# A change to a kernel

A Trainium2 kernel in raw Bass. Each change is traced through the code before it is run; then its result is given, and at the end why.

## The inputs

From the reference program:

~~~python
kernel_name = 'mk_decoder_preln_d2_seqx_r8_9c5384'
~~~

The reference program's inputs, by name, type and shape:

~~~text
x: float32 [16, 56, 256]
ctx_1024: float32 [16, 1500, 128]
L0_attn_Wq: float32 [256, 256]
L0_attn_bq: float32 [256]
L0_attn_Wk: float32 [256, 256]
L0_attn_bk: float32 [256]
L0_attn_Wv: float32 [256, 256]
L0_attn_bv: float32 [256]
L0_attn_Wo: float32 [256, 256]
L0_attn_bo: float32 [256]
L0_attn_alibi_slopes: float32 [16]
L0_xattn_Wq: float32 [256, 2048]
L0_xattn_Wk: float32 [128, 2048]
L0_xattn_Wv: float32 [128, 2048]
L0_xattn_Wo: float32 [2048, 256]
L0_xattn_gq: float32 [128]
L0_xattn_gk: float32 [128]
L0_ffn_factors: float32 [8, 256, 256]
L0_ffn_bias: float32 [256]
L1_attn_W_Q: float32 [256, 256]
L1_attn_W_K: float32 [128, 256]
L1_attn_W_V: float32 [128, 256]
L1_attn_W_O: float32 [256, 256]
L1_xattn_Wq: float32 [256, 256]
L1_xattn_bq: float32 [256]
L1_xattn_Wk: float32 [128, 256]
L1_xattn_bk: float32 [256]
L1_xattn_Wv: float32 [128, 256]
L1_xattn_bv: float32 [256]
L1_xattn_Wkv_dca: float32 [128, 512]
L1_xattn_bkv_dca: float32 [512]
L1_xattn_qn_w: float32 [16]
L1_xattn_qn_b: float32 [16]
L1_xattn_kn_w: float32 [16]
L1_xattn_kn_b: float32 [16]
L1_xattn_kn_dca_w: float32 [16]
L1_xattn_kn_dca_b: float32 [16]
L1_xattn_Wo: float32 [256, 256]
L1_xattn_bo: float32 [256]
L1_ffn_gate_w: float32 [16, 256]
L1_ffn_w1: float32 [16, 64, 256]
L1_ffn_w2: float32 [16, 256, 64]
L1_ffn_w3: float32 [16, 64, 256]
L1_ffn_ws_gate: float32 [256, 256]
L1_ffn_ws_up: float32 [256, 256]
L1_ffn_ws_down: float32 [256, 256]
L1_ffn_shared_gate_w: float32 [1, 256]
~~~

## The kernel

This version passes the check below. Parts that the changes do not touch are left out, as marked.

~~~python
from contextlib import ExitStack
import numpy as np
import concourse.bass as bass
from concourse import mybir
from concourse.alu_op_type import AluOpType as ALU
ACT = mybir.ActivationFunctionType
AX = mybir.AxisListType
F32 = mybir.dt.float32
F32R = mybir.dt.float32r
U32 = mybir.dt.uint32
P = 128
B, S, D = 16, 56, 256
R = 2 * S
NT = B // 2
G = 2
SL = 64
H, HD = 16, 16
HM = 8
KC = D // P
W = HM * S
C = 1500
CD = 128
CR = 125
CT = C // CR
NDCA = 16
XD = 128
E, FI = 16, 64
FA = E * FI + D
EW = FA // FI
CHUNK = 3
# ... lines 31 to 34 left out
LAG, LESS, EXP, PV = 3, 1, 2, 3
Q_BANKS, K_BANKS = (1, 5), (7, 6)
# ... lines 37 to 43 stand in the diff
    def credit(self, eng):
# ... lines 45 to 47 left out
def wait(eng, step, index):
    eng.wait_ge(step.sem, step.done(index))
def rows_in(layer, t):
    return CR if layer == 0 else min(CR, C - NDCA - t * CR)
def at_first(b):
    return isinstance(b, int) and b == 0
# ... lines 54 to 56 left out
        free = CHUNK * (c + 1) + (LAG if X == 0 else 0)
# ... lines 58 to 66 left out
def build(nc, a, out):
    ctx = ExitStack()
    with ctx:
        def sb(name, shape, dt=F32):
            return ctx.enter_context(nc.sbuf_tensor(name, shape, dt))
        def sem(name):
            return ctx.enter_context(nc.semaphore(name))
        by_engine = {"pe": [], "act": [], "dve": [], "pool": [], "sp": []}
        def step(name, n=1):
            s = Step(sem(name), n)
            by_engine[name.split("_")[0]].append(s)
            return s
        PS = ctx.enter_context(nc.psum_tensor("PS", [P, 8, 512], F32))
        x = sb("x", [P, NT, D])
        ident = sb("ident", [P, P])
        ones = sb("ones", [P, P])
        hmask = sb("hmask", [P, HM])
        cosT = sb("cosT", [P, R])
        sinT = sb("sinT", [P, R])
        causal = sb("causal", [P, S])
        rel = sb("rel", [P, S])
        slopes = sb("slopes", [P, H])
        eidx = sb("eidx", [P, E])
        bqk0 = sb("bqk0", [P, 2, KC])
        rows = sb("rows", [P, D])
        w_hi, w_lo = (sb(n, [P, H * XD], F32R) for n in ("w_hi", "w_lo"))
        c_hi, c_lo = (sb(n, [P, C], F32R) for n in ("c_hi", "c_lo"))
        q_hi, q_lo = (sb(n, [P, 2, W], F32R) for n in ("q_hi", "q_lo"))
        b_hi, b_lo = (w[0:1, 2 * D:3 * D] for w in (w_hi, w_lo))
        ones_r = w_hi[0:1, 3 * D:3 * D + P]
        keyT = sb("keyT", [P, 3, KC, CR])
        bk_x1 = sb("bk_x1", [P, D])
        lncol = sb("lncol", [P, 6])
# ... lines 100 to 105 stand in the diff
        lnrs = sb("lnrs", [P, G])
        xn = sb("xn", [P, G, D])
        xT = sb("xT", [P, G, KC, R])
        nhalf = sb("nhalf", [P, 64])
        QREG = B * H * S
        SREG = CT * H * S
        MREG = 4 * H * S + KC * D
# ... lines 113 to 115 left out
        def region(start, size):
            used[start] = 0
            def take(*shape):
                n = int(np.prod(shape))
                at = start + used[start]
                used[start] += n
                assert used[start] <= size, (start, used[start], size)
                v = big[:, at:at + n]
                names = "abcde"[:len(shape)]
                if len(shape) > 1:
                    v = v.rearrange(f"p ({' '.join(names)}) -> p {' '.join(names)}",
                                    **{names[i]: shape[i] for i in range(1, len(shape))})
                return v
            return take
        Q0, S0, M0, C0 = 0, QREG, QREG + SREG, QREG + SREG + MREG
# ... lines 131 to 133 left out
        take = region(Q0, QREG)
# ... lines 135 to 137 left out
        take = region(C0, CREG)
        wq0, wk0, wv0, wo0 = (take(KC, D) for _ in range(4))
        bv0 = take(D)
        take = region(Q0, QREG)
# ... lines 142 to 153 left out
        take = region(S0, SREG)
        factors = take(KC * D, 8)
        take = region(S0, SREG)
        w13 = take(KC, 2, FA)
        w2 = take(FA // P, D)
        wr = take(KC, E + 1)
# ... lines 160 to 167 stand in the diff
        bq_x1 = take(D)
# ... lines 169 to 172 left out
        wk_x1 = take(D)
# ... lines 174 to 178 left out
        take = region(M0, MREG)
        DCA = attention_buffers(region(S0 + KC * D + 2 * D + H * CD, H * D), take, take_c, NDCA)
        take = region(S0, SREG)
# ... lines 182 to 184 left out
        take = region(M0, MREG)
        wo_x0 = take(H, D)
        qn_a = region(S0 + KC * H * XD + 2 * H * CD, H * XD)(H, XD)
        take = region(C0, CREG)
# ... lines 189 to 193 left out
        take = region(Q0, QREG)
        Qall = take(B, 2, W)
        take = region(S0, SREG)
        Sall = take(CT, 2 * W)
        take = region(M0, MREG)
# ... lines 199 to 202 left out
        take = region(M0 + 4 * H * S, KC * D)
        fmix = take(KC, D)
        take = region(C0, CREG)
        sqr = take(2, 512)
        squared = sqr.rearrange("p a n -> p (a n)")[:, 3 * D:4 * D]
        def centred(t):
# ... lines 209 to 214 stand in the diff
        rkr = sb("rkr", [P, 6, H])
        mcol = sb("mcol", [P, 8])
        zcol = sb("zcol", [P, 8])
        mdiag = sb("mdiag", [P, 7, P])
        take = region(M0, MREG)
# ... lines 220 to 226 left out
        sp_w0 = sem("sp_w0")
# ... lines 228 to 233 stand in the diff
        dve_setup = sem("dve_setup")
# ... lines 235 to 256 left out
        act_whi, dve_wlo = sem("act_whi"), sem("dve_wlo")
# ... lines 258 to 261 left out
        pool_d, dve_d, act_p, dve_sum, pe_pv = (
            step("pool_d"), step("dve_d"), step("act_p"), step("dve_sum"), step("pe_pv"))
        pe_mT, dve_mcol, dve_diag, pe_mb, act_mb = (
            step("pe_mT"), step("dve_mcol", 2), step("dve_diag", 2), step("pe_mb", 2), step("act_mb", 2))
        pe_zc, dve_zcol, dve_zdiag, pe_zb, act_rz, act_un, dve_ot = (
            step("pe_zc"), step("dve_zcol"), step("dve_zdiag", 2), step("pe_zb", 2), step("act_rz"), step("act_un"), step("dve_ot"))
        act_ots, pool_ots = step("act_ots"), step("pool_ots")
        sp_wx1, pe_kd, dve_kd, act_kd, pool_kd, pe_kdT = (
            sem("sp_wx1"), sem("pe_kd"), sem("dve_kd"), sem("act_kd"), sem("pool_kd"), sem("pe_kdT"))
        pe_q1, dve_qs, act_q1s, dve_q1ss = step("pe_q1"), step("dve_qs"), step("act_q1s"), step("dve_q1ss")
        pool_q1v, pool_q1r, dve_q1n, pe_q1T = step("pool_q1v"), step("pool_q1r"), step("dve_q1n"), step("pe_q1T")
        act_q1, dve_q1m, dve_kmd, pool_yd = step("act_q1"), step("dve_q1m", 4), step("dve_kmd", 4), step("pool_yd")
# ... lines 274 to 279 stand in the diff
        pe_lg, dve_lg, dve_lm, dve_le, act_le = step("pe_lg"), step("dve_lg"), step("dve_lm"), step("dve_le"), step("act_le", 2)
# ... lines 281 to 286 left out
        def _(sp):
            for s in by_engine["sp"]:
                s.credit(sp)
            sp.dma_start(x[0:R, :, :], a["x"].rearrange("(j r) c -> r j c", r=R)).then_inc(sp_x, 16)
# ... lines 291 to 297 stand in the diff
            for dst, name in ((wq_x0, "wq_x0"), (wkT_x0, "wkT_x0"), (wvT_x0, "wvT_x0"), (wo_x0, "wo_x0"),
                              (wk_x0, "wk_x0"), (gqk, "gqk"), (lncol, "lncol"), (bvcol, "bvcol")):
                sp.dma_start(dst[:], a[name]).then_inc(sp_wx0, 16)
            def context(X):
                def part(b, c):
                    span = slice(c * CHUNK * CR, (c + 1) * CHUNK * CR)
                    sp.dma_start(cxT[:, span], a["ctxT"][b, :, span]).then_inc(sp_cxT[c].sem, 16)
                def part_rows(b, c):
                    span = slice(c * CHUNK * CR, (c + 1) * CHUNK * CR)
                    sp.dma_start(cxn[0:CR, c * CHUNK:(c + 1) * CHUNK, :],
                                 a["ctx"][b, span, :].rearrange("(t r) c -> r t c", r=CR)).then_inc(sp_cxn[c].sem, 16)
                def parts(b):
                    for c in range(CT // CHUNK):
                        wait(sp, act_chi, (X * B + b - 1) * (CT // CHUNK) + c)
                        wait(sp, dve_clo, (X * B + b - 1) * (CT // CHUNK) + c)
                        part(b, c)
                def parts_rows(b):
                    for c in range(CT // CHUNK):
                        wait(sp, pe_pv, (X * B + b - 1) * CT + CHUNK * c + CHUNK - 1)
# ... lines 317 to 329 stand in the diff
            sp.dma_start(factors, a["factors"]).then_inc(sp_fac, 16)
            wait(sp, pe_y, 2 * NT - 1)
            for dst, name in ((wq1, "wq1"), (wk1, "wk1"), (wv1, "wv1"), (wo1, "wo1")):
# ... lines 333 to 344 stand in the diff
            for dst, name in ((w13, "w13"), (w2, "w2"), (wr, "wr")):
                sp.dma_start(dst, a[name]).then_inc(sp_moe, 16)
            wait(sp, dve_x, 7 * NT - 1)
            sp.dma_start(out.rearrange("(j r) c -> r j c", r=R), x[0:R, :, :]).then_inc(sp_out, 16)
            sp.wait_ge(sp_out, 16)
        @block.tensor
        def _(pe):
# ... lines 352 to 361 left out
            def attention(js, U, V, J, ready, wout, row, values, between):
# ... lines 363 to 407 left out
                for g, j in enumerate(js):
                    wait(pe, act_cT, U + j)
                    project(j, J, [V.cT[:, g, k] for k in range(KC)], [wout[:, k, :] for k in range(KC)], row,
                            bank=Y_BANKS[g], banks=2)
            def project(j, J, left, right, row, bank=2, banks=1):
                wait(pe, dve_x, J + j - banks)
                for n, (le, ri) in enumerate(zip(left, right)):
                    ins = pe.matmul(PS[0:R, bank, 0:D], le, ri, start=(n == 0), stop=(row is None and n == len(left) - 1))
                if row is not None:
# ... lines 417 to 423 stand in the diff
                def between():
                    if more:
# ... lines 426 to 457 left out
            def value_output(pairs, wvT, wo, V):
                for n in range(H // 2):
                    wait(pe, act_vo, V + n - 2)
                    for h in range(2):
                        ins = pe.matmul(PS[:, 6 + n % 2, h * D:(h + 1) * D], wvT[0:pairs, 2 * n + h, :], wo[0:pairs, 2 * n + h, :],
                                        start=True, stop=True, skip_group_check=True)
                    ins.then_inc(pe_vo.sem, 1)
            def three_passes(out, left, right, more=False):
                (l_hi, l_lo), (r_hi, r_lo) = left, right
                pe.matmul(out, l_hi, r_hi, start=True, stop=False)
                pe.matmul(out, l_hi, r_lo, start=False, stop=False)
                return pe.matmul(out, l_lo, r_hi, start=False, stop=not more)
# ... lines 470 to 473 left out
            def tile_of(t, n_rows):
                return [c[:, t * CR:t * CR + n_rows] for c in (c_hi, c_lo)]
# ... lines 476 to 482 left out
            def scores(b, t):
                K = b * CT + t
# ... lines 485 to 487 left out
                wait(pe, dve_t, K - 1)
                for m in range(2):
                    ins = three_passes(PS[0:CR, 2 + m, 0:W], tile_of(t, CR), (q_hi[:, m, :], q_lo[:, m, :]))
                ins.then_inc(pe_sx.sem, 1)
# ... lines 492 to 508 stand in the diff
                n_rows = rows_in(1, t)
                wait(pe, act_k1T, b * CT + t)
                wait(pe, act_t, b * CT + t - 1)
                for m in range(2):
# ... lines 513 to 518 stand in the diff
                if t % CHUNK == 0:
                    wait(pe, sp_cxn[t // CHUNK], X * B + b)
                if t == 0:
                    wait(pe, act_un, X * B + b - 1)
                wait(pe, act_p, K)
                for m in range(2):
                    ins = pe.matmul(PS[:, 4 + m, 0:W], cxn[0:n_rows, t, :], Sall[0:n_rows, t, m * W:(m + 1) * W],
                                    start=(t == 0), stop=(t == CT - 1))
                ins.then_inc(pe_pv.sem, 1)
# ... lines 528 to 539 left out
            def sum_columns(u):
                wait(pe, dve_sum, u * CT + CT - 1)
                for q in range(7):
                    ins = pe.matmul(PS[:, 7, 4 * CR + q:4 * CR + q + 1], Zs[0:CR, q * P:(q + 1) * P], ones[0:CR, 0:1],
# ... lines 544 to 550 stand in the diff
                            if X == 0:
                                keys(b, u, 0)
# ... lines 553 to 564 stand in the diff
                        if u == 1 and before:
                            to_all_partitions(dve_diag, u0 - 1, pe_mb)
                        if stage and X == 0 and u < CT:
# ... lines 568 to 583 stand in the diff
                        j = i * G + g
                        wait(pe, act_ots, X * NT + j)
                        wait(pe, pool_ots, X * NT + j)
                        project(j, J, [OTs[:, g, h, :] for h in range(H)], [vo[:, h, :] for h in range(H)], row,
                                bank=2 + g, banks=2)
# ... lines 589 to 682 left out
            norm_T(range(G), 3 * NT)
# ... lines 684 to 692 stand in the diff
                    pe.wait_ge(dve_kd, 3 * n - 2)
# ... lines 694 to 736 left out
# ... lines 737 to 744 stand in the diff
# ... lines 745 to 794 left out
        def _(act):
# ... lines 796 to 842 left out
            def value_output(V):
                for n in range(H // 2):
                    wait(act, pe_vo, V + n)
                    act.copy(vo[:, 2 * n:2 * n + 2, :], PS[:, 6 + n % 2, :].rearrange("p (h d) -> p h d", h=2))\
                       .then_inc(act_vo.sem, 1)
            def squares(b, t, half):
                K = b * CT + t
                for n in (0, 1) if half == 0 else (2, 3):
# ... lines 851 to 855 left out
                    else:
                        wait(act, pool_vek, K - 2)
                        done = b * sum(ACC) + sum(ACC[:t]) + 4 * n
                        for h in range(4):
                            wait(act, act_scrap, done + h - 1)
                            ins = act.activation(scrap[0:CR, :], PS[0:CR, n % 2, h * XD:(h + 1) * XD], ACT.Square,
                                                 accum_out=ssr[0:CR, t % 2, 4 * n + h:4 * n + h + 1])
# ... lines 863 to 887 stand in the diff
                span = slice(c * CHUNK * CR, (c + 1) * CHUNK * CR)
# ... lines 889 to 894 left out
                act.copy(c_hi[:, span], cxT[:, span]).then_inc(act_chi.sem, 1)
            def split_queries(b):
                if not at_first(b):
                    wait(act, pe_sx, b * CT - 1)
                act.copy(q_hi[:, :, :], Qall[:, b]).then_inc(act_qhi.sem, 1)
# ... lines 900 to 913 stand in the diff
                    act.copy(Mb[0:CR, m * W:(m + 1) * W], PS[0:CR, 6 + m, 0:W]).then_inc(act_mb.sem, 1)
            def keep_sums(u):
                wait(act, pe_zb, u)
                wait(act, dve_ot, u - 1)
# ... lines 918 to 926 stand in the diff
                        if stage and u < CT:
# ... lines 928 to 934 stand in the diff
                            probabilities(X, b - 1, 0, XD ** -0.5)
                        if stage and X == 0 and u < CT:
# ... lines 937 to 943 left out
                        if stage and X == 1 and u >= LAG:
# ... lines 945 to 959 stand in the diff
                with act.Fori(0, NT // G) as i:
                    for g in range(G):
                        j = i * G + g
                        wait(act, dve_ot, X * B + B - 1)
                        wait(act, pe_y, (1 if X == 0 else 5) * NT + j - G)
                        act.copy(OTs[:, g, :, 0:S], Qall[:, 2 * j].rearrange("p m (h s) -> p (m h) s", h=HM))\
                           .then_inc(act_ots.sem, 1)
# ... lines 967 to 1016 left out
# ... lines 1017 to 1024 stand in the diff
            act.copy(b_hi, bk_x1[0:1, :]).then_inc(act_whi, 1)
            act.copy(ones_r, ones[0:1, :]).then_inc(act_whi, 1)
            for n in range(2):
                act.wait_ge(dve_kd, 2 * n + 1 if n == 0 else 3)
                act.activation(sq1a[:, n, :], kd[:, n, :], ACT.Square).then_inc(act_kd, 1)
# ... lines 1030 to 1049 left out
                tiles(i, True)
# ... lines 1051 to 1057 stand in the diff
                    if more:
# ... lines 1059 to 1079 left out
        def _(dve):
# ... lines 1081 to 1142 left out
            def add_rows(js, J, banks=(2, 2)):
# ... lines 1144 to 1150 stand in the diff
                              slopes[:, :].unsqueeze(2).broadcast_to([P, H, S]), ALU.mult).then_inc(dve_setup, 1)
# ... lines 1152 to 1225 left out
            def diagonal(col, after, n, done):
                wait(dve, after, n)
                for q in (slice(0, 4), slice(4, 7)):
                    size = q.stop - q.start
                    dve.tensor_tensor(mdiag[:, q, :], ident[:, :].unsqueeze(1).broadcast_to([P, size, P]),
                                      col[:, q].unsqueeze(2).broadcast_to([P, size, P]), ALU.mult).then_inc(done.sem, 1)
# ... lines 1232 to 1237 left out
                wait(dve, dve_mcol, u)
# ... lines 1239 to 1244 stand in the diff
                o = Qall[:, b].rearrange("p m w -> p (m w)")
                dve.tensor_tensor(o, o, rz[:, :], ALU.mult).then_inc(dve_ot.sem, 1)
# ... lines 1247 to 1267 left out
            def less_maximum(X, b, t):
                K = (X * B + b) * CT + t
                n_rows = rows_in(X, t)
                if t == 0:
                    wait(dve, act_mb, X * B + b)
                wait(dve, dve_mxr, K)
# ... lines 1274 to 1290 stand in the diff
                            key_norms(b, u)
# ... lines 1292 to 1295 left out
                        for c in split_now(X, b, u, stage, ahead):
# ... lines 1297 to 1303 stand in the diff
                            running_maximum(X, b, u - LAG)
                        if stage and X == 1 and u > LAG:
# ... lines 1306 to 1325 stand in the diff
            dve.tensor_tensor(w_lo[:, :], wk_x0, w_hi[:, :].bitcast(F32), ALU.subtract).then_inc(dve_wlo, 1)
# ... lines 1327 to 1412 left out
            def centre(v, n, at):
# ... lines 1414 to 1417 left out
                dve.tensor_scalar(mean[:, 0:n], mean[:, 0:n], 1.0 / HD, None, ALU.mult).then_inc(dve_setup, 1)
# ... lines 1419 to 1425 stand in the diff
            centre(bq_x1, H, 13)
            centre(bkv_d[:, 0:D], H, 16)
            centre(bk_x1, H, 19)
# ... lines 1429 to 1434 stand in the diff
                dve.tensor_tensor(kd[:, n, :], PS[:, 1, 0:D], bkv_d[:, 0:D], ALU.add).then_inc(dve_kd, 1)
# ... lines 1436 to 1551 left out
        def _(pool):
# ... lines 1553 to 1602 left out
            def cross_attention(X):
                def iteration(b, stage, before):
# ... lines 1605 to 1611 stand in the diff
                iteration(0, True, False)
# ... lines 1613 to 1615 left out
            def stage_outputs(X):
                with pool.Fori(0, NT // G) as i:
                    for g in range(G):
                        j = i * G + g
                        wait(pool, dve_ot, X * B + B - 1)
                        wait(pool, pe_y, (1 if X == 0 else 5) * NT + j - G)
                        pool.sem_inc(pool_beat, 1)
                        pool.tensor_copy(OTs[:, g, :, S:R], Qall[:, 2 * j + 1].rearrange("p m (h s) -> p (m h) s", h=HM))\
                            .then_inc(pool_ots.sem, 1)
# ... lines 1625 to 1653 left out
            pool.memset(DCA.qT, 0.0).then_inc(pool_init, 1)
            pool.memset(DCA.va, 1.0).then_inc(pool_init, 1)
            for n in range(2):
                pool.wait_ge(dve_kd, 2 * n + 2)
# ... lines 1658 to 1664 stand in the diff
                    wait(pool, pe_v, 2 * NT + i * G - 1)
# ... lines 1666 to 1668 left out
                for g, j in enumerate(js):
# ... lines 1670 to 1677 stand in the diff
    f = {n: np.asarray(t) for n, t in v.items()}
    def chunks(w):
        return np.ascontiguousarray(w.reshape(-1, P, w.shape[1]).transpose(1, 0, 2))
    def column(b):
        return np.ascontiguousarray(b.reshape(-1, P).T)
# ... lines 1683 to 1700 left out
    out.update(
# ... lines 1702 to 1704 left out
        wv1=chunks(f["L1_attn_W_V"].reshape(HD, HM, D).transpose(1, 0, 2).reshape(P, D).T),
# ... lines 1706 to 1719 stand in the diff
# ... lines 1720 to 1723 left out
    row = np.arange(P)
# ... lines 1725 to 1730 left out
    ang = (pos[None, :] * inv[d % half][:, None]).astype(np.float32)
# ... lines 1732 to 1737 stand in the diff
        eidx=np.broadcast_to(np.arange(E, dtype=np.float32), (P, E)),
        cosT=np.cos(ang), sinT=np.sin(ang) * sign[:, None],
# ... lines 1740 to 1753 left out
~~~

## The check

Each version is built for the chip and then run in the instruction-level simulator with its race detector on. The run must end, and the outputs must be finite and agree with the reference within bounds. A version can fail by a data race, a semaphore race, a deadlock, NaN or inf, wrong values, a read of memory that it has not written, or a refusal by the build. The simulator fills memory that was never written with NaN and refuses most reads of bytes that still belong to an earlier tile. The race detector takes semaphore waits and drains, with what follows from them, as order. Queue order serves between TensorE's matmuls and transposes, except in the row-tile case below; on another engine it does not order a compute instruction's write after an earlier compute instruction's read, whatever the distance. It also counts as data races, when nothing orders them, two engines on one PSUM bank and 32-partition quadrant, reads included; two matmuls from different row tiles of one tiling mode into one bank and quadrant; and two Pool instructions in which different Q7 cores both read or both write the same 16 partitions, the cores being counted from each operand's start partition. A wait on an engine's compute instruction covers its earlier compute instructions. Most reads of SBUF or PSUM bytes last written under another tensor's name are refused, padding included.

## Change 1, to the kernel above

~~~diff
--- before.py
+++ after.py
@@ -37,7 +37,9 @@
 V_BANKS = (2, 7)
 PT_BANKS = (5, 6, 0, 1)
 CT_BANKS, Y_BANKS = (0, 5), (2, 7)
-DIFF = (4 * S, 11 * S)
+DIFF = (4 * S, W * 2)
+HV = HD + 1
+QW = 4 * S
 class Step:
     def __init__(self, sem, n=1):
         self.sem, self.n = sem, n
@@ -100,6 +102,7 @@
         bvcol = sb("bvcol", [P, KC])
         gqk = sb("gqk", [P, 2])
         vo = sb("vo", [P, H, D])
+        zsel = sb("zsel", [P, P])
         lnst = sb("lnst", [P, G, 6])
         lnmv = sb("lnmv", [P, G, 2])
         lnve = sb("lnve", [P, G])
@@ -160,8 +163,9 @@
         take = region(S0, SREG)
         wq_x1 = take(KC, D)
         wkv_d = take(2 * D)
-        wvT_x1 = take(H, CD)
-        woh_x1 = take(H, D)
+        wv_x1 = take(D)
+        take(H * CD - D)
+        take(H, D)
         wo_x1 = take(KC, D)
         ydT = take(B * NDCA)
         kTd = take(KC, B * NDCA)
@@ -209,6 +213,20 @@
             return sqr.rearrange("p a n -> p (a n)")[:, (t % 3) * D:(t % 3 + 1) * D]
         cxT = take(C)
         cxn = take(CT, CD)
+        take = region(M0 + 4 * H * S, KC * D)
+        un = take(QW)
+        rzb = take(QW)
+        values_at = region(M0 + 4 * W, 4 * W)(6, H, HV), region(C0 + 1024 + C, CT * CD)(5, H, HV)
+        v_even = vo[:, :, :].rearrange("p h d -> p (h d)")[:, 0:CT * H * HV]\
+            .rearrange("p (t h d) -> p t h d", t=CT, h=H)
+        v_last = xn[:, :, :].rearrange("p g d -> p (g d)")[:, 0:H * HV].rearrange("p (t h d) -> p t h d", t=1, h=H)
+        wop_a = vo[:, :, :].rearrange("p h d -> p (h d)")[:, CT * H * HV:CT * H * HV + 3 * D]\
+            .rearrange("p (r d) -> p r d", r=3)
+        wop_x1 = [wop_a[:, 0], wop_a[:, 1], wop_a[:, 2], bk_x1[:, :]]
+        def value_tile(odd, t):
+            if not odd:
+                return v_even[:, t]
+            return values_at[0][:, t] if t < 6 else values_at[1][:, t - 6] if t < 11 else v_last[:, 0]
         scrap = sb("scrap", [P, XD])
         ssr = sb("ssr", [P, 2, H])
         vek = sb("vek", [P, 2, H])
@@ -228,6 +246,7 @@
         sp_wx0 = sem("sp_wx0")
         sp_fac = sem("sp_fac")
         sp_w1 = sem("sp_w1")
+        sp_wop = sem("sp_wop")
         sp_out = sem("sp_out")
         pool_init = sem("pool_init")
         pe_beat, dve_beat, pool_beat = sem("pe_beat"), sem("dve_beat"), sem("pool_beat")
@@ -274,6 +293,7 @@
         pe_k1, act_k1c, act_k1s, dve_k1ss = step("pe_k1"), step("act_k1c"), step("act_k1s"), step("dve_k1ss")
         pool_k1v, pool_k1r, dve_k1n, pe_k1T, act_k1T = (
             step("pool_k1v"), step("pool_k1r"), step("dve_k1n"), step("pe_k1T"), step("act_k1T"))
+        act_v, pe_zs, dve_zr = step("act_v"), step("pe_zs"), step("dve_zr")
         act_scrap = step("act_scrap")
         act_t = step("act_t")
         sp_moe = sem("sp_moe")
@@ -291,7 +311,7 @@
             for dst, name in ((ident, "ident"), (wq0, "wq0"), (wk0, "wk0"), (wv0, "wv0"), (bqk0, "bqk0")):
                 sp.dma_start(dst[:], a[name]).then_inc(sp_w0, 16)
             sp.dma_start(bv0[:, :], a["bv0"].partition_broadcast(P)).then_inc(sp_w0, 16)
-            for dst, name in ((hmask, "hmask"), (causal, "causal"), (rel, "rel"), (wo0, "wo0"), (cosT, "cosT"), (sinT, "sinT"), (eidx, "eidx")):
+            for dst, name in ((hmask, "hmask"), (causal, "causal"), (rel, "rel"), (zsel, "zsel"), (wo0, "wo0"), (cosT, "cosT"), (sinT, "sinT"), (eidx, "eidx")):
                 sp.dma_start(dst[:], a[name]).then_inc(sp_w0, 16)
             sp.dma_start(rows[0:P:32, :], a["rows"]).then_inc(sp_w0, 16)
             sp.dma_start(slopes[:, :], a["slopes"].partition_broadcast(P)).then_inc(sp_w0, 16)
@@ -317,13 +337,16 @@
                         part_rows(b, c)
                 for c in range(CT // CHUNK):
                     part(0, c)
-                for c in range(CT // CHUNK):
-                    part_rows(0, c)
+                if X == 0:
+                    for c in range(CT // CHUNK):
+                        part_rows(0, c)
                 parts(1)
                 with sp.Fori(1, B - 1) as b:
                     parts(b + 1)
-                    parts_rows(b)
-                parts_rows(B - 1)
+                    if X == 0:
+                        parts_rows(b)
+                if X == 0:
+                    parts_rows(B - 1)
             wait(sp, pe_qt, 4 * NT - 1)
             context(0)
             wait(sp, dve_ot, B - 1)
@@ -333,12 +356,14 @@
                 sp.dma_start(dst, a[name]).then_inc(sp_w1, 16)
             sp.wait_ge(dve_setup, 4)
             for dst, name in ((wq_x1, "wq_x1"), (wkv_d, "wkv_d"), (wo_x1, "wo_x1"), (ydT, "ydT"),
-                              (wk_x1, "wk_x1")):
+                              (wk_x1, "wk_x1"), (wv_x1, "wv_x1")):
                 sp.dma_start(dst, a[name]).then_inc(sp_wx1, 16)
-            sp.dma_start(wvT_x1[0:HD], a["wvT_x1"]).then_inc(sp_wx1, 16)
-            sp.dma_start(woh_x1[0:HD], a["woh_x1"]).then_inc(sp_wx1, 16)
             for dst, name in ((bq_x1, "bq_x1"), (bkv_d, "bkv_d"), (bk_x1, "bk_x1")):
                 sp.dma_start(dst[:, :], a[name].partition_broadcast(P)).then_inc(sp_wx1, 16)
+            sp.dma_start(wop_a, a["wop_x1"][:, 0:3]).then_inc(sp_wop, 16)
+            sp.wait_ge(act_whi, 4)
+            sp.wait_ge(dve_wlo, 2)
+            sp.dma_start(wop_x1[3], a["wop_x1"][:, 3]).then_inc(sp_wop, 16)
             wait(sp, dve_x, 5 * NT - 1)
             context(1)
             wait(sp, dve_ot, 2 * B - 1)
@@ -417,7 +442,7 @@
                     at = slice(32 * row, 32 * row + 1)
                     ins = pe.matmul(PS[0:R, bank, 0:D], ones[at, 0:R], rows[at, :], start=False, stop=True)
                 ins.then_inc(pe_y.sem, 1)
-            pe.wait_ge(sp_w0, 15 * 16)
+            pe.wait_ge(sp_w0, 16 * 16)
             pe.wait_ge(pool_init, 4)
             def tiles(i, more):
                 js = [i * G + g for g in range(G)]
@@ -492,17 +517,19 @@
             def keys_1(b, t):
                 k = b * CT + t
                 context_part(1, b, t)
-                wait(pe, act_k1s, k - 1)
+                wait(pe, act_v, k - 2)
                 n_rows = rows_in(1, t)
-                three_passes(PS[0:n_rows, 0, 0:D], tile_of(t, n_rows), (w_hi[:, 0:D], w_lo[:, 0:D]), more=True)
-                pe.matmul(PS[0:n_rows, 0, 0:D], ones_r[:, 0:n_rows], b_hi, start=False, stop=False)
-                pe.matmul(PS[0:n_rows, 0, 0:D], ones_r[:, 0:n_rows], b_lo, start=False, stop=True).then_inc(pe_k1.sem, 1)
+                bank = t % 2
+                three_passes(PS[0:n_rows, bank, :], tile_of(t, n_rows), (w_hi[:, 0:2 * D], w_lo[:, 0:2 * D]))
+                pe.matmul(PS[0:n_rows, bank, 0:D], ones_r[:, 0:n_rows], b_hi, start=False, stop=True, skip_group_check=True)
+                pe.matmul(PS[0:n_rows, bank, 0:D], ones_r[:, 0:n_rows], b_lo, start=False, stop=True, skip_group_check=True)\
+                    .then_inc(pe_k1.sem, 1)
             def keys_1T(b, t):
                 n_rows = rows_in(1, t)
                 wait(pe, dve_k1n, b * CT + t)
                 wait(pe, act_k1T, b * CT + t - 1)
                 for m in range(KC):
-                    ins = pe.transpose(PS[:, 1, m * CR:m * CR + n_rows],
+                    ins = pe.transpose(PS[:, 5, m * CR:m * CR + n_rows],
                                        centred(t)[0:n_rows, m * P:(m + 1) * P], ident[0:n_rows, 0:n_rows])
                 ins.then_inc(pe_k1T.sem, 1)
             def scores_1(b, t):
@@ -513,6 +540,25 @@
                     ins = pe.matmul(PS[0:n_rows, 2 + m, 0:W], keyT[:, t % 3, m, 0:n_rows], Qall[:, b, m, :],
                                     start=True, stop=True)
                 ins.then_inc(pe_sx.sem, 1)
+            def weighted_values(b, t, odd):
+                K = (B + b) * CT + t
+                n_rows = rows_in(1, t)
+                if t == 0:
+                    wait(pe, act_un, B + b - 1)
+                wait(pe, act_v, b * CT + t)
+                wait(pe, act_p, K)
+                for r in range(4):
+                    for j in range(4):
+                        h = 4 * r + j
+                        ins = pe.matmul(PS[32 * j:32 * j + HV, 4, r * S:(r + 1) * S], value_tile(odd, t)[0:n_rows, h, :],
+                                        Sall[0:n_rows, t, h * S:(h + 1) * S], start=(t == 0 and r == 0),
+                                        stop=(t == CT - 1 and r == 3), skip_group_check=True)
+                ins.then_inc(pe_pv.sem, 1)
+            def sums_to_heads(b):
+                wait(pe, act_un, B + b)
+                wait(pe, act_mb, B + b + 1 if not isinstance(b, int) or b < B - 1 else B + b)
+                wait(pe, dve_zr, b - 1)
+                pe.matmul(PS[:, 6, 0:QW], zsel[:, :], un, start=True, stop=True).then_inc(pe_zs.sem, 1)
             def weighted_context(X, b, t):
                 K = (X * B + b) * CT + t
                 n_rows = rows_in(X, t)
@@ -544,7 +590,7 @@
                                     start=True, stop=True, skip_group_check=True)
                 ins.then_inc(pe_zc.sem, 1)
             def cross_attention(X):
-                def iteration(b, stage, before, sums):
+                def iteration(b, stage, before, sums, odd=0):
                     u0 = X * B + b
                     for u in range(CT + LAG):
                         if stage and u < CT:
@@ -553,12 +599,18 @@
                             else:
                                 keys_1(b, u)
                         if before and PV <= u < CT + PV:
-                            weighted_context(X, b - 1, u - PV)
+                            if X == 0:
+                                weighted_context(X, b - 1, u - PV)
+                            else:
+                                weighted_values(b - 1, u - PV, not odd)
                         if stage and X == 1 and 2 <= u < CT + 2:
                             keys_1T(b, u - 2)
                         if u == 0 and (before or sums):
-                            wait(pe, act_rz, u0 - 3)
-                        if u == 0 and sums:
+                            if X == 0:
+                                wait(pe, act_rz, u0 - 3)
+                            else:
+                                wait(pe, dve_zr, b - 3)
+                        if u == 0 and sums and X == 0:
                             sum_columns(u0 - 2)
                         if u == 0 and before:
                             maxima_T(u0 - 1)
@@ -568,16 +620,23 @@
                             keys(b, u, 1)
                         if u >= LAG and stage:
                             (scores, scores_1)[X](b, u - LAG)
-                        if u == LAG + 2 and sums:
+                        if u == LAG + 2 and sums and X == 0:
                             if before:
                                 wait(pe, act_mb, u0 - 1)
                             to_all_partitions(dve_zdiag, u0 - 2, pe_zb)
-                iteration(0, True, False, False)
-                iteration(1, True, True, False)
-                with pe.Fori(2, B) as b:
-                    iteration(b, True, True, True)
-                iteration(B, False, True, True)
-                iteration(B + 1, False, False, True)
+                        if u == LAG + 2 and sums and X == 1:
+                            sums_to_heads(b - 2)
+                iteration(0, True, False, False, 0)
+                iteration(1, True, True, False, 1)
+                if X == 0:
+                    with pe.Fori(2, B) as b:
+                        iteration(b, True, True, True)
+                else:
+                    with pe.Fori(1, B // 2) as i:
+                        iteration(2 * i, True, True, True, 0)
+                        iteration(2 * i + 1, True, True, True, 1)
+                iteration(B, False, True, True, 0)
+                iteration(B + 1, False, False, True, 1)
             def output_rows(X, J, row):
                 with pe.Fori(0, NT // G) as i:
                     for g in range(G):
@@ -684,9 +743,8 @@
             with pe.Fori(0, NT // G - 1) as i:
                 tiles(i, True)
             tiles(NT // G - 1, False)
-            pe.wait_ge(sp_wx1, 10 * 16)
+            pe.wait_ge(sp_wx1, 9 * 16)
             wait(pe, dve_x, 4 * NT - 1)
-            value_output(HD, wvT_x1, woh_x1, H // 2)
             pe.wait_ge(dve_setup, 13)
             for n in range(2):
                 if n:
@@ -737,8 +795,14 @@
             wait(pe, dve_q1m, NT - 1)
             pe.wait_ge(dve_wlo, 3)
             wait(pe, dve_x, 5 * NT - 1)
+            pe.wait_ge(pool_init, 13)
+            pe.matmul(PS[:, 4, 0:QW], ident[:, :], un, start=True, stop=True)
             cross_attention(1)
-            output_rows(1, 5 * NT, None)
+            pe.wait_ge(sp_wop, 2 * 16)
+            for j in range(NT):
+                wait(pe, dve_ot, B + 2 * j + 1)
+                project(j, 5 * NT, [Qall[:, 2 * j, 0, r * R:(r + 1) * R] for r in range(4)],
+                        wop_x1, None, bank=2 + j % 2, banks=2)
             pe.wait_ge(sp_moe, 3 * 16)
             wait(pe, dve_x, 6 * NT - 1)
             def tiles(i, more):
@@ -863,25 +927,28 @@
                             ins.then_inc(act_scrap.sem, 1)
                         wait(act, act_scrap, done + 3)
                         act.sem_inc(act_sq.sem, 1)
-            def key_squares_1(b, t):
+            def key_squares_1(b, t, odd):
                 n_rows = rows_in(1, t)
+                bank = t % 2
                 wait(act, pe_k1, b * CT + t)
+                wait(act, dve_k1ss, b * CT + t - 1)
+                act.activation(squared[0:n_rows, :], PS[0:n_rows, bank, 0:D], ACT.Square).then_inc(act_k1s.sem, 1)
                 wait(act, pe_k1T, b * CT + t - 3)
-                act.copy(centred(t)[0:n_rows, :], PS[0:n_rows, 0, 0:D]).then_inc(act_k1c.sem, 1)
-                wait(act, dve_k1ss, b * CT + t - 1)
-                act.activation(squared[0:n_rows, :], PS[0:n_rows, 0, 0:D], ACT.Square).then_inc(act_k1s.sem, 1)
+                act.copy(centred(t)[0:n_rows, :], PS[0:n_rows, bank, 0:D]).then_inc(act_k1c.sem, 1)
+                wait(act, pe_pv, (B + b - 2) * CT + t)
+                act.copy(value_tile(odd, t)[0:n_rows, :, 1:HV],
+                         PS[0:n_rows, bank, D:2 * D].rearrange("p (h d) -> p h d", h=H)).then_inc(act_v.sem, 1)
             def keys_T(b, t):
                 n_rows = rows_in(1, t)
                 wait(act, pe_k1T, b * CT + t)
                 wait(act, pe_sx, B * CT + b * CT + t - 3)
-                act.activation(keyT[:, t % 3, :, 0:n_rows], PS[:, 1, 0:KC * CR].rearrange("p (m r) -> p m r", m=KC)[:, :, 0:n_rows],
+                act.activation(keyT[:, t % 3, :, 0:n_rows], PS[:, 5, 0:KC * CR].rearrange("p (m r) -> p m r", m=KC)[:, :, 0:n_rows],
                                ACT.Identity, scale=lncol[:, 2:3], bias=lncol[:, 3:4]).then_inc(act_k1T.sem, 1)
             def keep_scores(b, t):
                 n_rows = rows_in(1, t)
                 K = B * CT + b * CT + t
                 wait(act, pe_sx, K)
                 wait(act, pe_pv, K - CT)
-                wait(act, dve_sum, K - CT)
                 act.copy(Sall[0:n_rows, t, :].rearrange("p (m w) -> p m w", m=2), PS[0:n_rows, 2:4, 0:W])\
                    .then_inc(act_t.sem, 1)
             def split_context(X, b, c):
@@ -900,14 +967,16 @@
             def probabilities(X, b, t, scale):
                 K = (X * B + b) * CT + t
                 n_rows = rows_in(X, t)
-                wait(act, pool_d, K)
+                if X == 0:
+                    wait(act, pool_d, K)
                 wait(act, dve_d, K)
                 p = Sall[0:n_rows, t, :]
                 act.activation(p, p, ACT.Exp, scale=scale).then_inc(act_p.sem, 1)
             def keep_maxima(X, b):
                 u = X * B + b
+                if X == 0 and not at_first(b):
+                    wait(act, pool_d, u * CT - 1)
                 if X == 1 or not at_first(b):
-                    wait(act, pool_d, u * CT - 1)
                     wait(act, dve_d, u * CT - 1)
                 for m in range(2):
                     act.wait_ge(pe_mb.sem, pe_mb.done(u) - 1 + m)
@@ -918,9 +987,13 @@
                 act.copy(rz[:, :].rearrange("p (m w) -> p m w", m=2), PS[:, 6:8, 0:W]).then_inc(act_rz.sem, 1)
             def keep_outputs(X, b):
                 wait(act, pe_pv, (X * B + b) * CT + CT - 1)
-                act.copy(Qall[:, b], PS[:, 4:6, 0:W]).then_inc(act_un.sem, 1)
+                if X == 0:
+                    act.copy(Qall[:, b], PS[:, 4:6, 0:W]).then_inc(act_un.sem, 1)
+                else:
+                    wait(act, dve_ot, B + b - 1)
+                    act.copy(un, PS[:, 4, 0:QW]).then_inc(act_un.sem, 1)
             def cross_attention(X):
-                def iteration(b, stage, before, sums, ahead):
+                def iteration(b, stage, before, sums, ahead, odd=0):
                     for u in range(CT + LAG):
                         if stage and X == 0 and u == 2:
                             split_queries(b)
@@ -928,7 +1001,7 @@
                             if X == 0:
                                 squares(b, u, 0)
                             else:
-                                key_squares_1(b, u)
+                                key_squares_1(b, u, odd)
                         if u == 1 and before:
                             keep_maxima(X, b - 1)
                         if X == 0 and u == EXP and before:
@@ -945,15 +1018,21 @@
                             keep_scores(b, u - LAG)
                         if u == CT + LAG - 1 and before:
                             keep_outputs(X, b - 1)
-                        if u == LAG + 2 and sums:
+                        if u == LAG + 2 and sums and X == 0:
                             keep_sums(X * B + b - 2)
                 for c in range(CT // CHUNK):
                     split_context(X, 0, c)
-                iteration(0, True, False, False, True)
-                iteration(1, True, True, False, True)
-                with act.Fori(2, B - 1) as b:
-                    iteration(b, True, True, True, True)
-                iteration(B - 1, True, True, True, False)
+                iteration(0, True, False, False, True, 0)
+                iteration(1, True, True, False, True, 1)
+                if X == 0:
+                    with act.Fori(2, B - 1) as b:
+                        iteration(b, True, True, True, True)
+                else:
+                    with act.Fori(1, B // 2 - 1) as i:
+                        iteration(2 * i, True, True, True, True, 0)
+                        iteration(2 * i + 1, True, True, True, True, 1)
+                    iteration(B - 2, True, True, True, True, 0)
+                iteration(B - 1, True, True, True, False, 1)
                 iteration(B, False, True, True, False)
                 iteration(B + 1, False, False, True, False)
             def stage_outputs(X):
@@ -1017,8 +1096,8 @@
             with act.Fori(0, NT // G - 1) as i:
                 tiles(i, True)
             tiles(NT // G - 1, False)
-            act.wait_ge(sp_wx1, 10 * 16)
-            value_output(H // 2)
+            act.wait_ge(sp_wx1, 9 * 16)
+            act.copy(w_hi[:, D:2 * D], wv_x1)
             act.wait_ge(dve_setup, 13)
             act.copy(w_hi[:, 0:D], wk_x1).then_inc(act_whi, 1)
             act.wait_ge(dve_setup, 22)
@@ -1051,7 +1130,6 @@
             tiles(NT // G - 1, False)
             wait(act, dve_x, 5 * NT - 1)
             cross_attention(1)
-            stage_outputs(1)
             def tiles(i, more):
                 js = [i * G + g for g in range(G)]
                 def between():
@@ -1144,7 +1222,7 @@
                 for g, j in enumerate(js):
                     wait(dve, pe_y, J + j)
                     dve.tensor_tensor(x[0:R, j, :], x[0:R, j, :], PS[0:R, banks[g], 0:D], ALU.add).then_inc(dve_x.sem, 1)
-            dve.wait_ge(sp_w0, 15 * 16)
+            dve.wait_ge(sp_w0, 16 * 16)
             dve.wait_ge(sp_x, 16)
             dve.wait_ge(pool_init, 4)
             dve.tensor_tensor(abias[:, :, :], rel[:, :].unsqueeze(1).broadcast_to([P, H, S]),
@@ -1239,6 +1317,14 @@
             def reciprocal_sums(u):
                 wait(dve, pe_zc, u)
                 dve.reciprocal(zcol[:, 0:7], PS[:, 7, 4 * CR:4 * CR + 7]).then_inc(dve_zcol.sem, 1)
+            def outputs_1(b, odd):
+                wait(dve, pe_zs, b)
+                dve.reciprocal(rzb, PS[:, 6, 0:QW]).then_inc(dve_zr.sem, 1)
+                wait(dve, dve_zr, b)
+                wait(dve, act_un, B + b)
+                o = Qall[:, b - odd, 0, :].rearrange("p (r z s) -> p r z s", r=4, z=2)[:, :, odd]
+                dve.tensor_tensor(o, un.rearrange("p (r s) -> p r s", r=4), rzb.rearrange("p (r s) -> p r s", r=4), ALU.mult)\
+                   .then_inc(dve_ot.sem, 1)
             def outputs(X, b):
                 wait(dve, act_rz, X * B + b)
                 wait(dve, act_un, X * B + b)
@@ -1274,17 +1360,20 @@
                 s = Sall[0:n_rows, t, 0:DIFF[X]]
                 dve.tensor_tensor(s, s, Mb[0:n_rows, 0:DIFF[X]], ALU.subtract).then_inc(dve_d.sem, 1)
             def cross_attention(X):
-                def iteration(b, stage, before, sums, ahead):
+                def iteration(b, stage, before, sums, ahead, odd=0):
                     u0 = X * B + b
                     for u in range(CT + LAG):
                         if stage and X == 1 and u == 0:
                             key_sums(b, 0)
                         if u == 0 and before:
                             maxima(u0 - 1)
-                        if u == 0 and sums:
+                        if u == 0 and sums and X == 0:
                             reciprocal_sums(u0 - 2)
                         if u == 0 and before:
-                            diagonal(mcol, pe_zb, u0 - 3, dve_diag)
+                            if X == 0:
+                                diagonal(mcol, pe_zb, u0 - 3, dve_diag)
+                            else:
+                                diagonal(mcol, pe_mb, u0 - 2, dve_diag)
                         if stage and X == 0 and u == 2:
                             split_queries(b)
                         if stage and X == 0 and u < CT:
@@ -1297,7 +1386,7 @@
                             split_context(X, *c)
                         if before and 0 <= u - LESS < CT:
                             less_maximum(X, b - 1, u - LESS)
-                        if before and PV <= u < CT + PV:
+                        if X == 0 and before and PV <= u < CT + PV:
                             sum_probabilities(X, b - 1, u - PV)
                         if stage and X == 0 and u >= LAG:
                             scores(b, u - LAG)
@@ -1306,20 +1395,29 @@
                             running_maximum(X, b, u - LAG - 1)
                         if stage and X == 1 and u == CT + LAG - 1:
                             running_maximum(X, b, u - LAG)
-                        if u == LAG + 1 and sums:
+                        if u == LAG + 1 and sums and X == 0:
                             wait(dve, dve_zcol, u0 - 2)
                             diagonal(zcol, pe_mb, u0 - 1 if before else u0 - 2, dve_zdiag)
                         if u == LAG + 3 and sums:
-                            outputs(X, b - 2)
+                            if X == 0:
+                                outputs(X, b - 2)
+                            else:
+                                outputs_1(b - 2, odd)
                 for c in range(CT // CHUNK):
                     split_context(X, 0, c)
                 iteration(0, True, False, False, True)
                 iteration(1, True, True, False, True)
-                with dve.Fori(2, B - 1) as b:
-                    iteration(b, True, True, True, True)
-                iteration(B - 1, True, True, True, False)
-                iteration(B, False, True, True, False)
-                iteration(B + 1, False, False, True, False)
+                if X == 0:
+                    with dve.Fori(2, B - 1) as b:
+                        iteration(b, True, True, True, True)
+                else:
+                    with dve.Fori(1, B // 2 - 1) as i:
+                        iteration(2 * i, True, True, True, True, 0)
+                        iteration(2 * i + 1, True, True, True, True, 1)
+                    iteration(B - 2, True, True, True, True, 0)
+                iteration(B - 1, True, True, True, False, 1)
+                iteration(B, False, True, True, False, 0)
+                iteration(B + 1, False, False, True, False, 1)
             dve.wait_ge(sp_wx0, 8 * 16)
             dve.tensor_scalar(wkT_x0, wkT_x0, gqk[:, 0:1], gqk[:, 1:2], ALU.mult, ALU.mult).then_inc(dve_setup, 1)
             dve.wait_ge(act_whi, 1)
@@ -1419,7 +1517,7 @@
                 dve.wait_ge(dve_setup, at + 2)
                 dve.tensor_tensor(v, v, mean[:, 0:n].unsqueeze(2).broadcast_to([P, n, HD]), ALU.subtract)\
                    .then_inc(dve_setup, 1)
-            dve.wait_ge(sp_wx1, 10 * 16)
+            dve.wait_ge(sp_wx1, 9 * 16)
             centre(wq_x1.rearrange("p k n -> p (k n)"), KC * H, 4)
             centre(wkv_d[:, 0:D], H, 7)
             centre(wk_x1, H, 10)
@@ -1429,6 +1527,7 @@
             dve.wait_ge(dve_setup, 22)
             dve.wait_ge(act_whi, 4)
             dve.tensor_tensor(b_lo, bk_x1[0:1, :], b_hi.bitcast(F32), ALU.subtract).then_inc(dve_wlo, 1)
+            dve.tensor_tensor(w_lo[:, D:2 * D], wv_x1, w_hi[:, D:2 * D].bitcast(F32), ALU.subtract)
             dve.tensor_tensor(w_lo[:, 0:D], wk_x1, w_hi[:, 0:D].bitcast(F32), ALU.subtract).then_inc(dve_wlo, 1)
             for n in range(2):
                 dve.wait_ge(pe_kd, n + 1)
@@ -1605,7 +1704,7 @@
                     for u in range(CT + LAG):
                         if X == 1 and stage and u < CT:
                             key_norms_1(b, u)
-                        if before and 0 <= u - LESS < CT:
+                        if X == 0 and before and 0 <= u - LESS < CT:
                             less_maximum(X, b - 1, u - LESS)
                         if X == 0 and stage and u < CT:
                             key_norms(b, u)
@@ -1658,7 +1757,7 @@
                 pool.tensor_scalar(ss1a[:, n, :], ss1a[:, n, :], 1.0 / HD, 1e-6, ALU.mult, ALU.add).then_inc(pool_kd, 1)
                 pool.wait_ge(pool_kd, 2 * n + 1)
                 pool.tensor_tensor(rs1a[:, n, :], ss1a[:, n, :], nhalf[:, 0:H], ALU.pow).then_inc(pool_kd, 1)
-            pool.wait_ge(sp_wx1, 10 * 16)
+            pool.wait_ge(sp_wx1, 9 * 16)
             with pool.Fori(0, NT // G) as i:
                 js = [i * G + g for g in range(G)]
                 for g, j in enumerate(js):
@@ -1670,8 +1769,12 @@
                     wait(pool, dve_q1ss, j)
                     rsqrt_rows(rs1a[0:R, g, :], ss1a[0:R, g, :], R, H, pool_q1v, pool_q1r, j)
             wait(pool, dve_x, 5 * NT - 1)
+            pool.memset(un, 0.0).then_inc(pool_init, 1)
+            pool.memset(v_even[:, :, :, 0:1], 1.0).then_inc(pool_init, 1)
+            pool.memset(v_last[:, :, :, 0:1], 1.0).then_inc(pool_init, 1)
+            for part in values_at:
+                pool.memset(part[:, :, :, 0:1], 1.0).then_inc(pool_init, 1)
             cross_attention(1)
-            stage_outputs(1)
             with pool.Fori(0, NT // G) as i:
                 norm([i * G + g for g in range(G)], 5 * NT, 1e-5)
 def layout(v):
@@ -1706,14 +1809,16 @@
         wo1=chunks(f["L1_attn_W_O"].T),
         wq_x1=chunks(f["L1_xattn_Wq"]), wk_x1=f["L1_xattn_Wk"], wkv_d=f["L1_xattn_Wkv_dca"],
         bq_x1=f["L1_xattn_bq"], bk_x1=f["L1_xattn_bk"], bkv_d=f["L1_xattn_bkv_dca"],
-        wo_x1=chunks(f["L1_xattn_Wo"]), woh_x1=f["L1_xattn_Wo"].reshape(H, HD, D).transpose(1, 0, 2),
+        wo_x1=chunks(f["L1_xattn_Wo"]),
+        wop_x1=np.pad(f["L1_xattn_Wo"].reshape(4, 4, HD, D), ((0, 0), (0, 0), (1, 32 - HV), (0, 0)))
+        .reshape(4, P, D).transpose(1, 0, 2),
         ydT=f["ctx_1024"][:, C - NDCA:].reshape(B * NDCA, CD).T,
     )
     kv = np.concatenate([f["L1_xattn_Wk"], f["L1_xattn_Wv"]], axis=1).reshape(CD, H, 2, HD)
     bkv = np.concatenate([f["L1_xattn_bk"], f["L1_xattn_bv"]]).reshape(H, 2, HD)
     out.update(
         wk_x1=kv[:, :, 0].reshape(CD, D), bk_x1=bkv[:, 0].reshape(D),
-        wvT_x1=kv[:, :, 1].transpose(2, 1, 0), bvcol=column(bkv[:, 1].reshape(D)),
+        wv_x1=kv[:, :, 1].reshape(CD, D), bvcol=column(bkv[:, 1].reshape(D)),
         lncol=np.stack([np.concatenate([f[n]] * HM) for n in (
             "L1_xattn_qn_w", "L1_xattn_qn_b", "L1_xattn_kn_w", "L1_xattn_kn_b", "L1_xattn_kn_dca_w", "L1_xattn_kn_dca_b")], axis=1),
         w13=np.stack([chunks(np.concatenate([f[e].reshape(E * FI, D), f[w]]).T)
@@ -1732,6 +1837,7 @@
     sign = np.where(d < half, -1.0, 1.0).astype(np.float32)
     out.update(
         ident=np.eye(P, dtype=np.float32),
+        zsel=(row[:, None] == row[None, :] // 32 * 32).astype(np.float32),
         hmask=(row[:, None] // HD == np.arange(HM)[None, :]).astype(np.float32),
         rel=(key[None, :] - q[:, None]).astype(np.float32),
         causal=(key[None, :] <= q[:, None]).astype(np.float32),
~~~

### Trace

1. Hunks in order.
   - `DIFF[1]` becomes 896; `HV`=17, `QW`=224; `zsel` added (512 B per partition).
   - Region S0: `wvT_x1`/`woh_x1` become `wv_x1` plus two holes of the same total.
   - New views: `un`, `rzb` over `fmix`'s place, `value_tile` over `vo`, M0, the `cxn` place and `xn`, and `wop_x1` over `vo` and `bk_x1`.
   - New semaphores `sp_wop`, `act_v`, `pe_zs`, `dve_zr`.
   - SP: one more `sp_w0` load, one fewer `sp_wx1` load, two `sp_wop` loads, no context rows for X=1.
   - PE: 512-wide keys/values in banks 0/1, key transposes in bank 5, weighted values in bank 4, sums in bank 6, a new output projection.
   - ACT: reordered key work, value copies, `un`.
   - DVE: `outputs_1`, full-width subtraction, changed `mdiag` wait.
   - Pool: subtraction and staging removed for X=1, five memsets. Host layout follows.

2. Counts. `sp_w0`: 5+1+8+1+1=16, and the printed waits say 16. `sp_wx1`: 6 matrices plus 3 broadcasts=9, and all four waits say 9. `sp_wop`: 2, with PE waiting for 32. PE's `pool_init >= 13` needs 8 earlier increments; five are added here, but the lines making all the earlier ones are left out, so the 8 stays unconfirmed.

3. Sizes. `v_even` is 12·16·17=3264 and `wop_a` 768, together 4032 of `vo`'s 4096. `values_at` take 1632 of 1792 and 1360 of 1536. `v_last` takes 272 of 512. `un`+`rzb` take 448 of 512. The M0 order of `Mb` and its neighbours is left out; the views take the last two of four 896-wide places, which suit buffers that X=1 no longer uses. The SBUF total cannot be formed; growth is 512 B.

4. Can the `wop` loads overwrite live data? The part of `vo` that `wop_a` takes was last read by the X=0 output projection; SP passed `wait(sp, pe_y, 2 * NT - 1)` earlier. `bk_x1` is overwritten after `act_whi` 4 and `dve_wlo` 2, that is after `b_hi` and `b_lo` read it. The next subtraction reads `wk_x1`, not `bk_x1`. Both closed.

5. `w_hi[:, D:2D]` and `w_lo[:, D:2D]` carry no increment. Later increments on the same engines (`act_whi` 4, `dve_wlo` 3) cover them, and PE waits for `dve_wlo` 3 before X=1.

6. Keys, k=0,1,2: banks 0,1,0. PE waits `act_v` k-2, and `act_v` is ACT's last read of that bank. The 512 fp32 columns fill exactly one bank. The bias matmuls come with `start=False` on columns 0:256, whose bits the three passes have set, so they add. Transposes in bank 5 wait `act_k1T` k-1.

7. ACT now squares before it copies `centred`. Could DVE normalise early, having waited only for the squares? `act_k1c` has its own semaphore, but the DVE consumer lines are left out. No printed line shows a missing wait, so this remains a residual risk.

8. Weighted values. For t=0, r=0, each j starts its own quadrant 32j of bank 4. The Trainium skill's PSUM page says `first_mm` clears bits over the bank in the quadrants written; r=1..3 then find clear bits and overwrite, and t=1..11 add. Does `un` read never-written partitions 17..31 of a quadrant? `pe.matmul(PS[:, 4, 0:QW], ident[:, :], un, ...)` put zeros there after Pool's memset. The same page says bytes that a matmul does not write keep their data. Closed. K is 125 or 109 and M is 17 at 0/32/64/96, which are legal starts, and all use one row tile.

9. Value slots. Batch b writes parity b; ACT waits `pe_pv` of batch b-2 at the same t. PE in iteration b reads batch b-1 with `not odd`: iteration 2 reads 1, iteration 15 reads 14, iteration 16 reads 15. ACT runs 0, 1, pairs 2..13, then 14, 15; DVE the same; PE pairs 2..15. The ones column is memset by Pool after `dve_x` 5NT-1, disjoint from ACT's columns 1:17.

10. Bank 6. In iteration b, maxima broadcast at u=1, then `sums_to_heads(b-2)` at u=5 after `act_mb` of batch b-1. In iteration 16 `b-2`=14 waits for batch 15's maxima; in iteration 17 it waits for 15's again. The next broadcast follows `dve_zr` b-3. For b=2 that wait is on batch -1 and trivial: is bank 7 still being read by ACT for batch 0's maxima? PE in iteration 1 waited `act_p`, which follows `dve_d`, which follows `act_mb`. Closed.

11. DVE rewrites `rzb` after its own earlier read, and queue order does not serve. It waits `pe_zs` b, which waits `act_un` b, and ACT waited `dve_ot` b-1, the instruction that read `rzb`. That chain also protects `un`. The `rzb` read-after-write has `wait(dve, dve_zr, b)`.

12. `mdiag` waits `pe_mb` u0-2, its previous reader in X=1. At b=1 the last X=0 reader was the sum broadcast, already passed through `act_rz` in `outputs`. Removed waits: `dve_sum` in `keep_scores` has no X=1 reader left, since PE alone reads the exponentials and `pe_pv` K-CT stays. `pool_d` is no longer incremented in X=1, and the printed X=1 waits on it are gone.

13. Arithmetic. `zsel` spreads row 32j over its quadrant, so `rzb` is finite everywhere. Batch 2j and 2j+1 interleave as [r, z, s], so `Qall[:, 2j, 0, r*112:(r+1)*112]` gives the two batches' 112 rows. `wop` pads 1+16+15=32, putting zeros under the sum row. Overwriting `Qall` follows PE's scores of that batch through `pe_zs`. Projection banks 2/3 alternate with `dve_x` J+j-2.

14. Removed `value_output`: the `pe_vo`/`act_vo` waits go on PE and ACT together. The DCA buffer lies where `woh_x1` was; nothing loads there now, so its earlier-reader hazard vanishes. Whether an unseen wait counted those increments is left out. `stage_outputs(1)` goes on both engines, and no printed X=1 consumer of `OTs` remains.

15. Progress: ACT at (b,u) needs PE's values from iteration b-1; PE needs ACT two keys back; `sums_to_heads` needs ACT's previous iteration. No cycle appears.

16. Forecast: a pass. The riskiest new access is the full-partition read of bank 4 into `un`, closed by the `ident` matmul over zeros. The residue lies in the unseen DVE wait on `act_k1c` and the `pool_init` count.

Verdict before the run: it passes the check (chance of passing: 75 in 100).

### Result

The version passed the check.

## Why change 1 passed

A near version was refused by the build:

~~~text
AssertionError: matmul: the stationary operand (lhsT) lowers to [[33244, 128], [896, 2], [1, 56]], which must be a [K, M] pattern with exactly one free dimension (got 3 dims including the partition dim); slice or rearrange lhsT so its free dims merge (the compiler back end: "RHS AP can only have one free dimension")
  line 1842, in kernel: build(nc, aps, result)
  line 369, in build: @block.tensor
  line 797, in _: project(j, 5 * NT, [Qall[:, 2 * j:2 * j + 2, 0, r * S:(r + 1) * S] for r in range(4)],
  line 434, in project: ins = pe.matmul(PS[0:R, bank, 0:D], le, ri, start=(n == 0), stop=(row is None and n == len(left) - 1))
~~~

From that version to this one (the hunks that bear on the fault; 7 others are left out):

~~~diff
--- before.py
+++ after.py
@@ -793,8 +799,9 @@
             pe.matmul(PS[:, 4, 0:QW], ident[:, :], un, start=True, stop=True)
             cross_attention(1)
+            pe.wait_ge(sp_wop, 2 * 16)
             for j in range(NT):
                 wait(pe, dve_ot, B + 2 * j + 1)
-                project(j, 5 * NT, [Qall[:, 2 * j:2 * j + 2, 0, r * S:(r + 1) * S] for r in range(4)],
-                        [wop_x1[:, r, :] for r in range(4)], None, bank=2 + j % 2, banks=2)
+                project(j, 5 * NT, [Qall[:, 2 * j, 0, r * R:(r + 1) * R] for r in range(4)],
+                        wop_x1, None, bank=2 + j % 2, banks=2)
             pe.wait_ge(sp_moe, 3 * 16)
             wait(pe, dve_x, 6 * NT - 1)
@@ -1311,10 +1318,12 @@
                 wait(dve, pe_zc, u)
                 dve.reciprocal(zcol[:, 0:7], PS[:, 7, 4 * CR:4 * CR + 7]).then_inc(dve_zcol.sem, 1)
-            def outputs_1(b):
+            def outputs_1(b, odd):
                 wait(dve, pe_zs, b)
                 dve.reciprocal(rzb, PS[:, 6, 0:QW]).then_inc(dve_zr.sem, 1)
                 wait(dve, dve_zr, b)
                 wait(dve, act_un, B + b)
-                dve.tensor_tensor(Qall[:, b, 0, 0:QW], un, rzb, ALU.mult).then_inc(dve_ot.sem, 1)
+                o = Qall[:, b - odd, 0, :].rearrange("p (r z s) -> p r z s", r=4, z=2)[:, :, odd]
+                dve.tensor_tensor(o, un.rearrange("p (r s) -> p r s", r=4), rzb.rearrange("p (r s) -> p r s", r=4), ALU.mult)\
+                   .then_inc(dve_ot.sem, 1)
             def outputs(X, b):
                 wait(dve, act_rz, X * B + b)
@@ -1352,5 +1361,5 @@
                 dve.tensor_tensor(s, s, Mb[0:n_rows, 0:DIFF[X]], ALU.subtract).then_inc(dve_d.sem, 1)
             def cross_attention(X):
-                def iteration(b, stage, before, sums, ahead):
+                def iteration(b, stage, before, sums, ahead, odd=0):
                     u0 = X * B + b
                     for u in range(CT + LAG):
@@ -1394,14 +1403,20 @@
                                 outputs(X, b - 2)
                             else:
-                                outputs_1(b - 2)
+                                outputs_1(b - 2, odd)
                 for c in range(CT // CHUNK):
                     split_context(X, 0, c)
                 iteration(0, True, False, False, True)
                 iteration(1, True, True, False, True)
-                with dve.Fori(2, B - 1) as b:
-                    iteration(b, True, True, True, True)
-                iteration(B - 1, True, True, True, False)
-                iteration(B, False, True, True, False)
-                iteration(B + 1, False, False, True, False)
+                if X == 0:
+                    with dve.Fori(2, B - 1) as b:
+                        iteration(b, True, True, True, True)
+                else:
+                    with dve.Fori(1, B // 2 - 1) as i:
+                        iteration(2 * i, True, True, True, True, 0)
+                        iteration(2 * i + 1, True, True, True, True, 1)
+                    iteration(B - 2, True, True, True, True, 0)
+                iteration(B - 1, True, True, True, False, 1)
+                iteration(B, False, True, True, False, 0)
+                iteration(B + 1, False, False, True, False, 1)
             dve.wait_ge(sp_wx0, 8 * 16)
             dve.tensor_scalar(wkT_x0, wkT_x0, gqk[:, 0:1], gqk[:, 1:2], ALU.mult, ALU.mult).then_inc(dve_setup, 1)
~~~

The place that could most easily have broken is the stationary operand of the X=1 output projection. Two batches' rows must form one matmul operand.

In the near version the operand was `Qall[:, 2 * j:2 * j + 2, 0, r * S:(r + 1) * S]`. The message prints its lowering as `[[33244, 128], [896, 2], [1, 56]]`: 128 partitions, then two batches 2·W = 896 elements apart, then 56 columns. Those two free dims cannot merge. The rule, exactly one free dimension for lhsT, comes from the message.

Here `outputs_1` writes batch b into `Qall[:, b - odd, 0, :].rearrange("p (r z s) -> p r z s", r=4, z=2)[:, :, odd]`. The even batch fills z=0 and the odd batch z=1 of the even batch's row. The operand `Qall[:, 2 * j, 0, r * R:(r + 1) * R]` is then 112 contiguous columns, and four of them fill W = 448.

The parity is right because iterations b and b-2 share it: DVE passes 0 and 1 in the pairs 2..13, then 0 at 14, 1 at 15, 0 at 16 and 1 at 17. PE waits `dve_ot` of `B + 2 * j + 1`, the odd batch, and so covers both writes. `Qall` is overwritten only after `pe_zs`, which follows PE's own scores of both batches.

On a chip. No chip run of this version is shown, and a pass in the simulator leaves that open.

The trace in hindsight. The forecast was right. Two details are false, without effect on the verdict. Step 4 says that the next subtraction reads `wk_x1`, but the one right after `b_lo` reads `wv_x1` and only the one after that reads `wk_x1`; neither reads `bk_x1`. Step 2 says that the lines making all the earlier `pool_init` increments are left out, but two of them are printed, the memsets of `DCA.qT` and `DCA.va`. Step 13 comes nearest the deciding place: it has the [r, z, s] interleave and the 112-row slice, but treats them as arithmetic and does not test the operand's free dimensions, which is what the near version failed on. Steps 2, 7, 12 and 14 rest partly on left-out lines. The pass settles for the simulator the `pool_init` count of step 2, the `act_k1c` consumer of step 7 and the removed increments of step 14. Step 16 names bank 4 as the riskiest access; the zeroing matmul does close it, but no run printed here shows the kernel without that matmul (not run).

To carry over. When a matmul's stationary operand is gathered from two separate rows of a buffer, write out its lowered steps and counts and check that the free dims merge into one; if the layout is interleaved for that, check the writer's parity in every peeled and looped iteration.
